# A change to a kernel

A Trainium2 kernel in Tile. Each change is traced through the code before it is run; then its result is given, and at the end why.

## The inputs

The reference program's inputs, by name, type and shape:

~~~text
x: float32 [16, 1024, 128]
adj: float32 [16, 1024, 1024]
nodemask: int32 [16, 1024]
L0_gnn_Wv: float32 [128, 128]
L0_gnn_bv: float32 [128]
L0_gnn_Wk: float32 [128, 128]
L0_gnn_bk: float32 [128]
L0_gnn_Wq: float32 [128, 128]
L0_gnn_bq: float32 [128]
L0_gnn_Wo: float32 [128, 128]
L0_gnn_bo: float32 [128]
L1_gnn_Wr1: float32 [128, 128]
L1_gnn_Wx1: float32 [128, 128]
L1_gnn_b1: float32 [128]
L1_gnn_g1: float32 [128]
L1_gnn_be1: float32 [128]
L1_gnn_Wr2: float32 [128, 128]
L1_gnn_Wx2: float32 [128, 128]
L1_gnn_b2: float32 [128]
L1_gnn_g2: float32 [128]
L1_gnn_be2: float32 [128]
L1_gnn_Wr3: float32 [128, 128]
L1_gnn_Wx3: float32 [128, 128]
L1_gnn_b3: float32 [128]
L1_gnn_g3: float32 [128]
L1_gnn_be3: float32 [128]
L1_gnn_Wl: float32 [384, 128]
L1_gnn_bl: float32 [128]
~~~

## The kernel

This version passes the check below. Parts that the changes do not touch are left out, as marked.

~~~python
from contextlib import ExitStack
import concourse.bass as bass
import concourse.tile as tile
from concourse import mybir
from concourse._compat import with_exitstack
F32 = mybir.dt.float32
BF = mybir.dt.bfloat16
H16 = mybir.dt.float16
I32 = mybir.dt.int32
AF = mybir.ActivationFunctionType
OP = mybir.AluOpType
AX = mybir.AxisListType
P = 128
# ... lines 14 to 20 left out
S = 2 * P
ITER = 7
# ... lines 23 to 26 left out
GROUP = 4
# ... lines 28 to 34 left out
def _advance(gen, n=1):
    for _ in range(n):
# ... lines 37 to 39 left out
class Clock:
    def __init__(self):
        self.now, self.queue = 0, []
    def later(self, n, fn):
        self.queue.append((self.now + n, fn))
# ... lines 45 to 50 left out
    def _run(self, is_due):
        due = sorted((q for q in self.queue if is_due(q[0])), key=lambda q: q[0])
        self.queue = [q for q in self.queue if not is_due(q[0])]
        for _, fn in due:
            fn()
class Dilation:
    def __init__(self, tc, adj, accT, ones, jp, identf, pool, psum, rows, rows_psum, clock):
# ... lines 58 to 71 left out
        self.after = const("d_after", [P, P], BF)
        nc.vector.tensor_scalar(self.after, jp, 0.0, None, op0=OP.is_lt)
        nc.vector.scalar_tensor_tensor(self.after, self.identb, BIG, self.after, op0=OP.mult, op1=OP.add)
# ... lines 75 to 78 left out
        self.half = const("d_half", [P, 1], BF)
        nc.vector.memset(self.half, 0.5)
        self.one_k = const("d_one_k", [P, 1])
        nc.vector.memset(self.one_k, -ONE_K)
        ii = const("d_ii", [P, S], I32)
        nc.gpsimd.iota(ii, pattern=[[1, S]], base=1, channel_multiplier=0)
        self.iota = const("d_iota", [P, S], H16)
# ... lines 86 to 96 left out
        self.neghalf = const("d_neghalf", [P, 1], BF)
        nc.vector.memset(self.neghalf, -0.5)
# ... lines 99 to 106 left out
        self.code = const("d_code", [P, B, S], H16)
# ... lines 108 to 184 left out
    def sort(self, b0):
        nc = self.nc
        small = lambda name, shape, dtype=F32: self.pool.tile(shape, dtype, name=name)
        both = slice(b0, b0 + 2)
        away = self.away[b0 // 2 % 2]
# ... lines 190 to 213 left out
        nc.vector.tensor_add(pos, pos, special)
        yield
        nc.vector.tensor_add(rank[:, :, 1, :], rank[:, :, 1, :], core)
        for i in range(2):
            nc.vector.tensor_sub(tmp, rank[:, :, i, :], pos)
            nc.vector.tensor_mul(tmp, tmp, kind[:, :, i, :])
            nc.vector.tensor_add(pos, pos, tmp)
            yield
        nc.vector.tensor_copy(self.slot[:, both, :], pos)
        nc.vector.tensor_add(tmp, kind[:, :, 0, :], kind[:, :, 1, :])
        pick = small("pick", [P, 2, NB])
        nc.vector.scalar_tensor_tensor(pick, pos, 1.0, tmp, op0=OP.add, op1=OP.mult)
        self.pick[b0] = pick
        yield
    def gather(self, b):
        nc = self.nc
        used = self.used[:, b:b + 1]
        onehot = self.pool.tile([P, NB, S], H16, name="onehot", bufs=1)
        for k in range(NB):
            nc.vector.tensor_scalar(onehot[:, k, :], self.iota, self.pick[b - b % 2][:, b % 2, k:k + 1], None, op0=OP.is_equal)
            if k % 2:
                yield
        pi = self.bank([P, 1], F32)
        for k in range(NB):
            nc.tensor.matmul(pi, onehot[:, k, :P], self.node16[:, k:k + 1], start=(k == 0), stop=(k == NB - 1))
        yield
        row = self.pool.tile([P, 1], I32, name="row")
        nc.vector.tensor_scalar(row, pi, float(b * N), None, op0=OP.add)
        rows = self.pool.tile([P, N], F32, name="rows", bufs=1)
        nc.gpsimd.indirect_dma_start(out=rows, out_offset=None, in_=self.adj.rearrange("b n m -> (b n) m"),
                                     in_offset=bass.IndirectOffsetOnAxis(ap=row[:, 0:1], axis=0))
        yield
        left = self.pool.tile([P, N], H16, name="left", bufs=1)
        nc.vector.tensor_tensor_scan(left[:, ::-1], rows[:, ::-1], rows[:, ::-1], 0.0, op0=OP.add, op1=OP.bypass)
        yield
        codes = self.pool.tile([P, N], H16, name="codes", bufs=1)
        nc.vector.scalar_tensor_tensor(codes, rows, 1023.0, left, op0=OP.mult, op1=OP.add)
        yield
        pt = self.bank([P, NB, P], H16)
        for k in range(NB):
            nc.tensor.transpose(pt[:, k, :], codes[:, k * P:(k + 1) * P], self.identh)
        yield
        turned = self.pool.tile([P, NB, P], H16, name="turned", bufs=1)
        for h in range(2):
            nc.scalar.activation(turned[:, 4 * h:4 * h + 4, :], pt[:, 4 * h:4 * h + 4, :], AF.Copy)
            yield
        pq = self.bank([P, S], F32)
        for k in range(NB):
            nc.tensor.matmul(pq, turned[:, k, :], onehot[:, k, :], start=(k == 0), stop=(k == NB - 1))
        yield
        dg = self.pool.tile([P, P], BF, name="dg")
        nc.vector.scalar_tensor_tensor(dg, pq[:, :P], used, self.identf, op0=OP.mult, op1=OP.mult,
                                       accum_out=self.dcode[:, b:b + 1])
        nc.vector.tensor_scalar(self.own[:, b, :], dg, 512.0, None, op0=OP.is_gt)
        nc.vector.scalar_tensor_tensor(self.code[:, b, :P], pq[:, :P], used, self.up, op0=OP.mult, op1=OP.mult)
        nc.scalar.activation(self.code[:, b, P:], pq[:, P:], AF.Copy, scale=used)
        yield
    def solve(self, b0, b1):
        nc = self.nc
        G, start = b1 - b0, b0
        small = lambda name, bufs=1: self.pool.tile([P, B], F32, name=name, bufs=bufs)[:, :G]
        base, even, past, skip, mid, half = (small(f"s{i}") for i in range(6))
        theta, hit = (self.pool.tile([P, GROUP], H16, name=n, bufs=1) for n in ("theta", "hit"))
        theta, hit = theta[:, :G], hit[:, :G]
        nc.vector.tensor_scalar(base, self.dcode[:, b0:b1], 0.5, -511.75, op0=OP.mult, op1=OP.add)
        y = base
        def thresholds(y):
            nc.vector.tensor_scalar(half, y, ROUND, ROUND, op0=OP.add, op1=OP.subtract)
            nc.vector.tensor_tensor(even, y, half, op=OP.is_lt)
            nc.vector.tensor_scalar(past, y, 5.0, 8192.0, op0=OP.is_lt, op1=OP.mult)
            yield
            nc.vector.scalar_tensor_tensor(skip, y, 5.0, even, op0=OP.is_gt, op1=OP.mult)
            nc.vector.scalar_tensor_tensor(mid, y, 0.5, past, op0=OP.is_gt, op1=OP.mult)
            nc.vector.scalar_tensor_tensor(theta, skip, 1023.5, mid, op0=OP.add, op1=OP.add)
            nc.vector.scalar_tensor_tensor(hit, half, 1024.0, past, op0=OP.add, op1=OP.add)
        def masks(b0, b1, width):
            G = b1 - b0
            m1, m2 = (self.pool.tile([P, GROUP, P] if width == P else [P, 1, width], BF, name=f"{n}_{width}",
                                     bufs=1 if width == P else 2)[:, :G] for n in ("m1", "m2"))
            code = self.code[:, b0:b1, :width]
# ... lines 294 to 322 stand in the diff
        yield from thresholds(y)
        yield
        thl, htl, um1, u = (small(f"t{i}") for i in range(4))
        nc.vector.tensor_scalar(um1, used, -4.0 * BIG, 5.0 * BIG - 1024.0, op0=OP.mult, op1=OP.add)
        nc.vector.tensor_add(thl, theta, um1)
        nc.vector.scalar_tensor_tensor(htl, half, BIG + 1.0, past, op0=OP.add, op1=OP.add)
        nc.vector.tensor_scalar(u, self.dcode[:, b0:b1], -1023.0, None, op0=OP.add)
        nc.vector.tensor_scalar(um1, self.dcode[:, b0:b1], -1024.0, None, op0=OP.add)
        slots = self.pool.tile([P, 2], F32, name="slots", bufs=1)
# ... lines 332 to 365 stand in the diff
            rd = self.pool.tile([P, 2], F32, name="rd")
            nc.vector.tensor_scalar(rd[:, 0:1], kd, 1.0, None, op0=OP.max)
            nc.vector.reciprocal(rd[:, 1:2], rd[:, 0:1])
# ... lines 369 to 375 stand in the diff
            nc.scalar.activation(self.accT[:, b, :], pt, AF.Copy)
            yield
    def verdict(self, nodemask, keep, recips):
        nc = self.nc
        good = self.pool.tile([P, 9], F32, name="good", bufs=1)
        nm = self.pool.tile([P, P], I32, name="nm", bufs=1)
        nc.sync.dma_start(nm, nodemask.rearrange("b (k i) -> (b k) i", i=P))
        yield
        wide = lambda: self.pool.tile([P, P], F32, name="wide", bufs=2)
        flat = lambda t: t.rearrange("p a b -> p (a b)")
        w = wide()
        nc.vector.tensor_add(w, flat(self.deg), flat(self.zeros))
        nc.vector.tensor_scalar(w, w, float(N), None, op0=OP.subtract)
        v = wide()
        nc.vector.tensor_mul(v, w, w)
        nc.vector.tensor_scalar(v, v, 0.25, None, op0=OP.is_lt)
        nc.vector.tensor_reduce(good[:, 0:1], v, axis=AX.X, op=OP.min)
        yield
        w = wide()
        nc.vector.tensor_scalar(w, flat(self.odd), 0.5, None, op0=OP.is_lt)
        v = wide()
        nc.vector.tensor_scalar(v, flat(self.diagonal), 0.5, None, op0=OP.is_gt)
        nc.vector.tensor_mul(w, w, v)
        nc.vector.tensor_reduce(good[:, 1:2], w, axis=AX.X, op=OP.min)
        yield
        for i, (src, limit, op) in enumerate(((self.sizes[:, :, 0], P + 0.5, OP.is_lt),
                                              (self.sizes[:, :, 1], S + 0.5, OP.is_lt), (self.moved, 0.5, OP.is_lt))):
            w = wide()
            nc.vector.tensor_scalar(w[:, :B], src, limit, None, op0=op)
            nc.vector.tensor_reduce(good[:, 2 + i:3 + i], w[:, :B], axis=AX.X, op=OP.min)
            yield
        w = wide()
        nc.vector.tensor_scalar(w, nm, 0.0, None, op0=OP.not_equal)
        v = wide()
        nc.vector.tensor_scalar(v, nm, 1.0, None, op0=OP.is_equal)
        nc.vector.tensor_mul(w, w, v)
        nc.vector.tensor_reduce(good[:, 5:6], w, axis=AX.X, op=OP.min)
        yield
        w = wide()
        nc.vector.tensor_scalar(w, flat(recips), 1e-37, None, op0=OP.is_gt)
        v = wide()
        nc.vector.tensor_scalar(v, flat(recips), 2.0, None, op0=OP.is_lt)
        nc.vector.tensor_mul(w, w, v)
        nc.vector.tensor_reduce(good[:, 6:7], w, axis=AX.X, op=OP.min)
        nc.vector.tensor_reduce(good[:, 7:8], good[:, 0:7], axis=AX.X, op=OP.min)
        bad = self.pool.tile([P, 1], BF, name="bad", bufs=1)
        nc.vector.tensor_scalar(bad, good[:, 7:8], -1.0, 1.0, op0=OP.mult, op1=OP.add)
        yield
        pb = self.bank([P, 1], F32)
        nc.tensor.matmul(pb, self.onesb, bad, start=True, stop=True)
        yield
        self.flag = keep.tile([P, 1], I32, name="flag")
        nc.vector.tensor_copy(self.flag, pb)
        yield
@with_exitstack
def gnn_kernel(ctx: ExitStack, tc: tile.TileContext, a, out):
    nc = tc.nc
    with tc.tile_pool(name="verdict", bufs=1) as vp:
        flag = fast(tc, a, out, vp)
        bad = nc.values_load(flag[0:1, 0:1])
    tc.strict_bb_all_engine_barrier()
    with tc.If(bad > 0):
        general(tc, a, out)
@with_exitstack
def fast(ctx: ExitStack, tc: tile.TileContext, a, out, vp):
    nc = tc.nc
    x_in, adj = a["x"], a["adj"]
    ctx.enter_context(tc.manual_schedule())
    consts = ctx.enter_context(tc.tile_pool(name="consts", bufs=1))
    dram = ctx.enter_context(tc.tile_pool(name="dram", bufs=1, space=bass.MemoryType.DRAM))
    x2_d = [dram.tile([N, XW], F32, name=f"x2_d{b}") for b in range(B)]
    jp = consts.tile([P, P], I32, name="jp")
    nc.gpsimd.iota(jp, pattern=[[1, P]], base=0, channel_multiplier=-1)
    identf = consts.tile([P, P], F32, name="identf")
    nc.vector.tensor_scalar(identf, jp, 0.0, None, op0=OP.is_equal)
    eps = consts.tile([P, 1], F32, name="eps")
    nc.vector.memset(eps, EPS)
    full = consts.tile([P, P], BF, name="full")
    nc.vector.memset(full, 1.0)
    def apart(d, own, *others):
# ... lines 456 to 550 left out
    with ExitStack() as s1:
        att = s1.enter_context(tc.tile_pool(name="att", bufs=2))
        aps = s1.enter_context(tc.tile_pool(name="aps", bufs=2, space=PSUM))
# ... lines 554 to 561 left out
        def project(b):
            xt = X[b]
            hn = att.tile([P, NB, D], F32, name="hn", bufs=1)
            hT = att.tile([P, N], F32, name="hT", bufs=1)
            at = dict(name="pm", bufs=1) if b else dict(name="ps", bufs=2)
            ln = att.tile([P, 2, NB // 2, 2], F32, name="ln")
            engine = nc.gpsimd if b else nc.vector
            yield from moments(xt, att, ln[:, 0], ln[:, 1], engine)
            yield from normalize(engine, hn, xt, ln[:, 0], ln[:, 1])
            yield from transposed(hn, hT, lambda: aps, at["name"], at["bufs"])
            Q[b] = att.tile([P, N], F32, name="qT")
            K[b] = att.tile([P, N], F32, name="kT")
            vT = att.tile([P, N], F32, name="hn", bufs=1)
            V[b] = att.tile([P, NB, D + 1], F32, name="vw")
            nc.vector.memset(V[b][:, :, D], 1.0)
            for w, bias, o in ((wq, bq, Q[b]), (wk, bk, K[b]), (wv, bv, vT)):
                if o is vT:
                    at = dict(name="pm", bufs=1)
                for g in range(2):
                    pp = aps.tile([P, 512], F32, **at)
                    nc.tensor.matmul(pp, w, hT[:, 512 * g:512 * g + 512], start=True, stop=True)
                    later(1, lambda g=g, pp=pp, bias=bias, o=o: nc.scalar.activation(
                        o[:, 512 * g:512 * g + 512], pp, AF.Relu, bias=bias))
                    yield
            for g in range(2):
                pp = aps.tile([P, 4, P], F32, **at)
                for k in range(4):
                    j = 4 * g + k
                    nc.tensor.matmul(pp[:, k, :], vT[:, j * P:(j + 1) * P], wo, start=True, stop=True)
                later(1, lambda g=g, pp=pp: nc.vector.tensor_add(V[b][:, 4 * g:4 * g + 4, :D], pp,
                                                                 bo[:, None, :].to_broadcast([P, 4, P])))
                yield
        def norms_of_x2(b, small):
            halves = lambda c: X[b][:, :, c].rearrange("p (a t) -> p a t", t=2)
            yield from moments(X[b], small, halves(D + 1), halves(D + 2))
        def scores(b, g, k):
            p = aps.tile([P, 512], F32, name="ps")
            c = slice(512 * g, 512 * g + 512)
            nc.tensor.matmul(p, K[b][:, k * P:(k + 1) * P], Q[b][:, c], start=True, stop=True)
            e = att.tile([P, 512], F32, name="e", bufs=16)
            later(1, lambda: nc.scalar.activation(e, p, AF.Exp))
            later(2, lambda: nc.vector.tensor_mul(e, e, AB_[b][:, k, c]))
            return e
        pairs = {}
        def values(b, g, E, i, part):
            q = 4 * g + i
            if q % 2 == 0 and part == 0:
                pairs[b] = aps.tile([P, 2, D + 1], F32, name="po")
            po = pairs[b]
            for k in range(2 * part, 2 * part + 2):
                nc.tensor.matmul(po[:, q % 2, :], E[k][:, i * P:(i + 1) * P], V[b][:, k, :], start=(k == 0),
                                 stop=(k == NB - 1))
            if part < 3 or q % 2 == 0:
                return
            o = att.tile([P, 2, D], F32, name="o")
            rec = recips[:, b, q - 1:q + 1]
            x = X[b][:, q - 1:q + 1, :D]
            later(1, lambda: nc.vector.reciprocal(rec, po[:, :, D]))
            for h in range(2):
                later(2 + h, lambda h=h: nc.scalar.activation(o[:, h, :], po[:, h, :D], AF.Relu, scale=rec[:, h:h + 1]))
            later(5, lambda: nc.vector.tensor_add(x, x, o))
        def store(b):
            for k in range(NB):
                scatter(x2_d[b], dil.slot[:, b, k:k + 1], X[b][:, k, :], f"x2_{b}")
                yield
            X.pop(b)
        every = lambda first, n, by: [first + by * j for j in range(n)]
        AT_PROJECT = [m + every(m[4] + 4, 4, 1) + every(m[4] + 12, 10, 3)
                      for m in ([1, 9, 14, 15, 16], [0, 1, 3, 5, 6])]
        AT_LOAD = every(1, 2 * NB, 3)
        AT_BOUND = [[0] + [first + 3 * (j // 2) + j % 2 for j in range(2 * NB)] for first in (9, 3)]
        AT_MIRRORS = ([20, 23, 29, 33, 35, 39, 42, 44], [13, 16, 19, 22, 25, 29, 33, 41])
        AT_SORT = [27, 29, 31, 32, 33, 35, 36]
        AT_GATHER = ([37, 38, 39, 41, 44, 45, 51, 55, 59, 60, 61, 65, 66],
                     [68, 69, 70, 71, 74, 75, 81, 85, 89, 90, 91, 93, 94])
        AT_NORMS = ([30, 57, 67, 68, 71], [42, 44, 58, 67, 70])
        AT_STORE = every(75, NB, 2)
        LAST_NORMS, LAST_STORE = [42, 44, 46, 48, 50], every(54, NB, 2)
        agenda = []
        gathering = {}
# ... lines 642 to 648 stand in the diff
                late = lambda ticks: [TICKS // 2 + t // 2 for t in ticks]
                plan(values0, start, [3, 6, 9, 12])
            else:
                late = lambda ticks: ticks
            plan(dil.bound(i), start, late(AT_BOUND[odd]))
            plan(dil.mirrors(i), start, late(AT_MIRRORS[odd]))
            if i + 1 < B:
                plan(project(i + 1), start, late(AT_PROJECT[odd]))
                plan(load_adj(i + 1), start, late(AT_LOAD))
            if odd:
                plan(dil.sort(i - 1), start, AT_SORT)
                for b, ticks in zip((i - 1, i), AT_GATHER):
                    gathering[b] = dil.gather(b)
                    plan(gathering[b], start, ticks)
            if i:
                last = i == B - 1
                plan(norms_of_x2(i - 1, att), start, LAST_NORMS if last else AT_NORMS[odd])
                plan(store(i - 1), start, LAST_STORE if last else AT_STORE)
            for b0, b1, t0, t1 in GROUPS:
                if t0 // TICKS == i:
                    n = solve_pieces(b0, b1)
                    plan(dil.solve(b0, b1), 0, [t0 + j * (t1 - t0) // n for j in range(n)])
        AB_ = {}
        def load_adj(b):
            g = dil.load(b)
            next(g)
            AB_[b] = dil.A[b][0]
            yield
            yield from g
        load_x(0)
        first = load_adj(0)
        _advance(first, 4)
        wq, wk, wv, wo = (load_const("w_" + n, [P, P], a[n]) for n in ("L0_gnn_Wq", "L0_gnn_Wk", "L0_gnn_Wv", "L0_gnn_Wo"))
        bq, bk, bv = (column("L0_gnn_b" + n) for n in "qkv")
        bo = row_all("L0_gnn_bo")
        load_x(1)
        some = att.tile([P, 4 * P], F32, name="e", bufs=16)
        nc.gpsimd.memset(some, 1.0)
        idle = aps.tile([P, 4 * P], F32, name="pm", bufs=1)
        for _ in range(6):
            nc.tensor.matmul(idle, identf, some, start=True, stop=True)
        values0 = project(0)
        for _ in range(5 + 4 + 2 + 4):
            next(values0)
            clock.tick()
        clock.flush()
        _advance(first, 2)
        prev = None
        tick = 0
        def pace():
            nonlocal tick
            clock.tick()
            for gen, ticks in agenda:
                while ticks and ticks[0] <= tick:
                    ticks.pop(0)
                    _advance(gen)
            tick += 1
        def step(i):
            nonlocal prev
            plan_step(i)
            for g in range(2):
                E = []
                for k in range(NB):
                    E.append(scores(i, g, k))
                    if i == 0 and g == 0:
                        _advance(first, 2)
                    pace()
                    for h in range(2):
                        if prev:
                            values(*prev, k // 2, k % 2 * 2 + h)
                        pace()
                prev = (i, g, E)
        XT = {}
        def load_x2(b):
            XT[b] = xpool.tile([P, NB, XW], F32, name="xt")
            nc.sync.dma_start(XT[b], x2_d[b].rearrange("(k p) d -> p k d", p=P))
        for i in range(B):
            if i + 2 < B:
                load_x(i + 2)
            if i == B - 1:
# ... lines 729 to 748 left out
        def enter(b):
# ... lines 750 to 754 left out
            def parts():
                yield from normalize(nc.vector if b < 2 else nc.gpsimd, hn, xt, halves(D + 1), halves(D + 2))
                yield from transposed(hn, hT, lambda: ps, "pt", 2)
# ... lines 758 to 775 left out
    def last_of_dilation():
        for part in range(13 - gather_left, 13):
            next(gathering[B - 1])
            for _ in range(1 + GATHER_IDLE.get(part, 0)):
                yield
        yield from dil.solve(LAST, B)
    def last_stores():
        yield from norms_of_x2(B - 1, work)
        yield from store(B - 1)
# ... lines 785 to 794 left out
    def flags(b0):
        group = slice(b0, b0 + GROUP)
        t = mark_of[b0 // GROUP % 2]
# ... lines 798 to 897 left out
    def batchnorm(k, weights):
# ... lines 899 to 904 left out
        for i, w in enumerate(weights):
            t = few.tile([P, P], F32, name=f"ws{i}", bufs=2)
            nc.scalar.activation(t, w, AF.Copy, scale=m[:, 4:5])
            scaled.append(t)
# ... lines 909 to 930 left out
    with tc.tile_pool(name="ps1", bufs=2, space=PSUM, reuse_waits="tile") as ps:
        for _ in H[0][1]:
# ... lines 933 to 939 left out
        def beside1():
# ... lines 941 to 947 left out
            if tick // 8 in (2, 5, 8) and tick % 8 < 5:
                if tick % 8 == 0:
                    marking.append(flags(GROUP * (tick // 24)))
# ... lines 951 to 971 left out
        marking.append(flags(LAST))
# ... lines 973 to 981 left out
    with big:
# ... lines 983 to 1014 left out
        with tc.tile_pool(name="w3", bufs=3, reuse_waits="tile") as own:
# ... lines 1016 to 1035 left out
            def scatter_rows(b, y):
                for k in range(NB):
                    waiting.append((ticks3 + 2, lambda k=k: scatter(y_d[b], nodes[:, b, k:k + 1], y[:, k, :], f"y_{b}")))
# ... lines 1039 to 1056 left out
            for _ in turn(*prev):
# ... lines 1058 to 1082 left out
        def final(b, h):
            first = [final_half(h, g) for g in range(2)] if b == order[0] else None
            for g in range(2):
                pz = first[g] if first else final_half(h, g)
                nc.tensor.matmul(pz, full, bias, start=False, stop=True)
                half = rows_z(b)[:, 4 * g:4 * g + 4, :]
                add(half, half, pz)
                if b in STAY:
                    for k in range(4 * g, 4 * g + 4):
                        waiting.append((ticks3 + 3, lambda k=k: scatter_out(b, k)))
# ... lines 1093 to 1121 left out
def general(ctx: ExitStack, tc: tile.TileContext, a, out):
# ... lines 1123 to 1129 left out
    adjT_d = [[dram.tile([P, NB, 512], F32, name=f"adjT_d{b}_{h}") for h in range(2)] for b in range(B)]
# ... lines 1131 to 1186 left out
    with ExitStack() as s1:
# ... lines 1188 to 1191 left out
        aps = s1.enter_context(tc.tile_pool(name="aps", bufs=2, space=bass.MemoryType.PSUM))
# ... lines 1193 to 1299 left out
        def attention():
# ... lines 1301 to 1308 left out
            for b in range(B):
# ... lines 1310 to 1314 left out
                yield from layernorm_T(xt, hn, hT, att, aps, "pm")
# ... lines 1316 to 1332 left out
                E, S = {}, {}
                def scores(q):
# ... lines 1335 to 1339 left out
                    for g in range(2):
# ... lines 1341 to 1343 left out
                        ps.append(p)
# ... lines 1345 to 1357 left out
                    E[q], S[q] = lg, m
                def values(q):
                    lg, m = E.pop(q), S.pop(q)
# ... lines 1361 to 1381 left out
                for q in range(NB + 1):
                    if q < NB:
                        yield from scores(q)
                    if q:
                        yield from values(q - 1)
# ... lines 1387 to 1391 left out
        for i, _ in enumerate(dilation()):
# ... lines 1393 to 1397 left out
    with ExitStack() as s2:
# ... lines 1399 to 1448 left out
        with ExitStack() as s3:
# ... lines 1450 to 1466 left out
            for b in range(B):
# ... lines 1468 to 1472 left out
                for _ in layernorm_T(xt, hn, hT, r1, psw, "pm"):
# ... lines 1474 to 1593 left out
def kernel(**inputs):
    import numpy as np
    import concourse.bacc as bacc
    from concourse.bass_utils import run_bass_kernel_spmd
# ... lines 1598 to 1609 left out
~~~

## The check

Each version is built for the chip and then run in the instruction-level simulator with its race detector on. The run must end, and the outputs must be finite and agree with the reference within bounds. A version can fail by a data race, a semaphore race, a deadlock, NaN or inf, wrong values, a read of memory that it has not written, or a refusal by the build. The simulator fills memory that was never written with NaN and refuses most reads of bytes that still belong to an earlier tile. Tile gives a tile its slot at its first write; tiles of one tag take their slots in the order in which the code first writes them, while other ready work may be reordered; a deadlock over slots is found when the kernel is built.

## Change 1, to the kernel above

~~~diff
--- before.py
+++ after.py
@@ -294,29 +294,34 @@
             for m, t, op in ((m1, theta, OP.is_gt), (m2, hit, OP.is_equal)):
                 t = t[:, b0 - start:b1 - start, None].to_broadcast([P, G, width])
                 nc.vector.tensor_tensor(m, code, t, op=op)
+                yield m
+        def removed(b):
+            m, m2 = masks(b, b + 1, S)
+            nc.vector.tensor_sub(m, m, m2)
+            return m
+        def idle(n):
+            for _ in range(n):
                 yield
-            return m1, m2
         for it in range(ITER):
             nc.vector.tensor_scalar(past, y, 5.0, 8192.0, op0=OP.is_lt, op1=OP.mult)
             nc.vector.tensor_add(skip, y, past)
             nc.vector.tensor_scalar(hit, skip, ROUND, ROUND - 1024.0, op0=OP.add, op1=OP.subtract)
-            yield
             nc.vector.scalar_tensor_tensor(even, skip, 1024.0, hit, op0=OP.add, op1=OP.is_lt)
             nc.vector.scalar_tensor_tensor(theta, even, 1023.5, past, op0=OP.add, op1=OP.add)
             yield
-            m1, m2 = yield from masks(b0, b1, P)
-            yield
-            yield
+            m = []
+            for t in masks(b0, b1, P):
+                m.append(t)
+                yield
+            yield from idle(4)
             py = self.bank([P, B], F32, own=True)
             for g in range(G):
-                nc.tensor.matmul(py[:, g:g + 1], m1[:, g, :], self.half, start=True, stop=False)
-                nc.tensor.matmul(py[:, g:g + 1], m2[:, g, :], self.neghalf, start=False, stop=True)
-            yield
-            yield
+                nc.tensor.matmul(py[:, g:g + 1], m[0][:, g, :], self.half, start=True, stop=False)
+                nc.tensor.matmul(py[:, g:g + 1], m[1][:, g, :], self.neghalf, start=False, stop=True)
+            yield from idle(2)
             new = small("y", 2)
             nc.vector.tensor_add(new, base, py[:, :G])
             last, y = y, new
-            yield
         used = self.used[:, b0:b1]
         nc.vector.tensor_tensor(half, last, y, op=OP.not_equal)
         nc.vector.tensor_mul(self.moved[:, b0:b1], half, used)
@@ -332,34 +337,30 @@
         nc.vector.tensor_scalar(slots[:, 0:1], self.node[:, 0:1], 0.0, None, op0=OP.add)
         nc.vector.tensor_scalar(slots[:, 1:2], self.node[:, 0:1], float(P), None, op0=OP.add)
         yield
+        m = removed(b0)
+        yield from idle(4)
         for b in range(b0, b1):
             g = b - b0
-            m, m2 = yield from masks(b, b + 1, S)
-            nc.vector.tensor_sub(m, m, m2)
-            yield
-            yield
             po = self.bank([P, 2 + 2 * P], F32, own=True)
             for s in range(2):
                 nc.tensor.matmul(po[:, s:s + 1], m[:, 0, s * P:(s + 1) * P], self.half, start=True, stop=True)
             pl = po[:, 2:2 + P]
             nc.tensor.matmul(pl, m[:, 0, :P], self.after, start=True, stop=False)
             nc.tensor.matmul(pl, self.own[:, b, :], self.after, start=False, stop=True)
-            yield
+            yield from idle(2)
             valid = self.pool.tile([P, 2], F32, name="valid")
             nc.vector.tensor_scalar(valid, slots, self.sizes[:, b, 1:2], None, op0=OP.is_lt)
             nc.vector.tensor_sub(valid[:, 0:1], valid[:, 0:1], self.used[:, b:b + 1])
             nc.vector.scalar_tensor_tensor(self.ones[:, b, :], po[:, :2], 0.25, valid, op0=OP.is_lt, op1=OP.mult)
             low, l2 = (self.pool.tile([P, P], BF, name=f"low{i}") for i in range(2))
             nc.vector.tensor_scalar(low, pl, um1[:, g:g + 1], thl[:, g:g + 1], op0=OP.add, op1=OP.is_gt)
-            yield
             nc.vector.tensor_scalar(l2, pl, u[:, g:g + 1], htl[:, g:g + 1], op0=OP.add, op1=OP.is_equal)
             nc.vector.tensor_sub(low, low, l2)
-            yield
-            yield
+            yield from idle(4)
             pa = po[:, 2 + P:]
             nc.tensor.matmul(pa, low, self.identb, start=True, stop=False)
             nc.tensor.matmul(pa, self.identb, low, start=False, stop=True)
-            yield
+            yield from idle(2)
             acc = self.pool.tile([P, P], F32, name="acc")
             kd = self.kept_deg[:, b:b + 1]
             nc.vector.scalar_tensor_tensor(acc, pa, 1.0, self.onesf, op0=OP.min, op1=OP.mult, accum_out=kd)
@@ -369,7 +370,8 @@
             nc.vector.tensor_scalar(acc, acc, rd[:, 1:2], None, op0=OP.mult)
             nc.vector.scalar_tensor_tensor(acc, self.identf, self.ones[:, b, 0:1], acc, op0=OP.mult, op1=OP.add)
             yield
-            yield
+            m = removed(b + 1) if b + 1 < b1 else None
+            yield from idle(3)
             pt = self.bank([P, P], F32, own=True)
             nc.tensor.transpose(pt, acc, self.identf)
             yield
@@ -642,7 +644,7 @@
         def plan(gen, start, ticks):
             agenda.append((gen, [start + t for t in ticks]))
         def solve_pieces(b0, b1):
-            return 9 * ITER + 3 + 13 * (b1 - b0)
+            return 9 * ITER + 7 + 14 * (b1 - b0)
         def plan_step(i):
             start, odd = i * TICKS, i % 2
             if i == 0:
~~~

### Trace

1. The diff, in order.
 - `masks` becomes a generator that yields each mask. New `removed(b)` unpacks it at width S and subtracts in place, and new `idle(n)` yields n times. Tags are `m1_128`, `m2_128`, `m1_256`, `m2_256`.
 - Iteration body: yields move, masks are collected in list `m`, and `py` matmuls read `m[0]` and `m[1]`.
 - Tail: `removed(b0)` comes before the loop over b. Yields around `po`, `low`, `l2` and `pa` are regrouped.
 - `removed(b + 1)` is emitted after `acc` and before `pt`.
 - `solve_pieces` goes from `9 * ITER + 3 + 13 * G` to `9 * ITER + 7 + 14 * G`.

2. Is the unpacking `m, m2 = masks(b, b + 1, S)` legal? The loop in `masks` runs over two triples and yields once per triple, so the unpack receives m1, then m2, and the third request ends the generator. Both `tensor_tensor` instructions are emitted before the subtract. The m1/m2 tuple is built when the body first runs. Exactly two values arrive.

3. Scope of names. `masks` has its own `b0`, `b1`, `G`, `m`, `t`, while `start` is the outer `b0`. For b = start + 2, `theta[:, 2:3, None]` broadcasts to [P, 1, 256] and `code` is `self.code[:, b:b+1, :256]`; the shapes agree. `removed` has a local `m`. In `solve`, `m` is first a list, then a tile, then None after the last b. Nothing reads None: at b = b1 - 1 it is assigned and the loop ends.

4. Iteration body, trip 0. One piece emits `base`, `past`, `skip`, `hit`, `even`, `theta`, all on the Vector engine, then one yield. `for t in masks(b0, b1, P)` emits m1 and yields, emits m2 and yields, then gives four idles. Matmuls for g = 0..G-1 read m[0][:, g, :] with start and m[1][:, g, :] with stop, the same operands in the same order. Two idles, then `new = base + py`. Trip 1 begins in that same piece with `past` computed from the new `y`, which was just emitted. The data dependency is visible to Tile through the tile, so the missing yield drops no wait.

5. Slots over the iterations. `m1_128` has one buffer: trip 1's first write comes after trip 0's matmuls in program order, so the old tile's readers stand earlier. `y` has two. At trip 2 `new` takes trip 0's slot; trip 0's tile was read as `y` by trip 1's `past`, `skip` and `half`-free chain, all emitted before. After trip 6, `last` is trip 5's tile and `y` is trip 6's. Both are live in the two slots for `not_equal`.

6. Correction to step 5: `half` is not written in the iterations at all; `past` and `skip` are the readers of `y`. The conclusion about slots stands.

7. Does solve read `code` too early, now that the first mask comes one piece sooner? The gather's last piece writes `dcode[:, b:b+1]`, `own`, and both halves of `code` together. Solve's piece 0 already reads `dcode[:, b0:b1]` for `base`, before and after the change. The first mask read follows that, so an order that satisfies `base` satisfies the masks.

8. Count of pieces, old: per iteration 1 + 1 + 2 + 2 + 2 + 1 = 9. Middle: one in `thresholds`, one after it, one after `slots` = 3. Per b: 2 + 2 + 1 + 1 + 2 + 1 + 2 + 1 + 1 = 13. That matches the old constant.
 New: per iteration 1 + 2 + 4 + 2 = 9. Middle: 3 + idle(4) = 7. Per b: idle 2, 4, 2, then 1 + 3, then 1 after the transpose and 1 after the activation = 14. For G = 4 this is 63 + 7 + 56 = 126, equal to the constant. The 126th advance stops at the yield after the last `accT` copy, so everything is emitted.

9. Placement on ticks. Pieces land at `t0 + j * (t1 - t0) // n`; with j = n - 1 the last stays below t1 for n = 118 and for n = 126. One group's work thus cannot newly spill past its t1, where a following solve might first write the one-buffer tags `s0`..`s5`, `theta`, `hit`. The GROUPS table is left out.

10. Tail masks. `m1_256` and `m2_256` have two buffers each. For b0, `removed` writes slot 0 and the matmuls of `po[:, s:s+1]` and the first `pl` matmul read it. After `acc` of b0, `removed(b0+1)` writes slot 1. `removed(b0+2)` reuses slot 0, whose PE readers were emitted a full trip before. The write carries a wait on PE progress that needs nothing later on the Vector queue: those matmuls need only m, `own`, constants and a free bank. No cycle forms.

11. Are `theta` and `hit` still the final ones at `removed(b0+1)`? They are last written in `thresholds(y)`; `thl`, `htl`, `um1`, `u` are other tiles, and the loop over b writes neither. `m` is in place in `tensor_sub(m, m, m2)`: same element in and out, bf16 values 0 or 1, and exact.

12. PSUM. `po` is 258 fp32 = 1032 bytes, inside a 2 KiB bank. `pl` is read by `low` and `l2` before `pa`'s start=True matmul in program order. The Trainium skill's PSUM page says `first_mm` clears bits, not data, over the bank; the two `po` columns and `pl` are closed groups by then, so nothing is lost. Tile serializes same-bank accesses of PE and Vector. `pt` is taken after `acc` has read `pa`, so even one own bank suffices. `removed(b + 1)` touches SBUF only, so it holds no bank.

13. `low` and `l2` now share a piece. `l2` reads `pl`, `u`, `htl`; the subtract follows both. The transpose of `acc` still follows the `acc` chain, and the new mask instructions between them write neither `acc` nor `rd`.

14. The last group runs through `yield from dil.solve(LAST, B)`, with no piece constant there. If G = 4 it needs 8 more steps. Whether its driver drains it before `accT` of that group is read, or before a pool closes, lies in lines left out. No printed line gives a fixed count.

15. Weighing. Every count, slot rotation and name closes on printed lines. The riskiest new access is the early write of the width-256 mask for b + 1 while trip b is unfinished. It is closed by `bufs=1 if width == P else 2` and by the matmuls on the old mask standing earlier in program order. The residual risk is the unseen driver of the last group. The forecast is a pass.

Verdict before the run: it passes the check (chance of passing: 88 in 100).

### Result

The version passed the check. It also gave the right result on a Trainium2 chip.

## Why change 1 passed

A near version read memory that it had not written, or went out of bounds:

~~~text
RuntimeError: Attempt to read data for sbuf tensor accT_89 (id: 10) accessed memory that's uninitialized
~~~

From that version to this one:

~~~diff
--- before.py
+++ after.py
@@ -645,5 +645,5 @@
             agenda.append((gen, [start + t for t in ticks]))
         def solve_pieces(b0, b1):
-            return 9 * ITER + 6 + 14 * (b1 - b0)
+            return 9 * ITER + 7 + 14 * (b1 - b0)
         def plan_step(i):
             start, odd = i * TICKS, i % 2
~~~

`plan` turns each planned `dil.solve(b0, b1)` into `n` ticks, and each due tick calls `_advance(gen)` once. `n` must therefore be no smaller than the number of the generator's yields, because the last piece emits `nc.scalar.activation(self.accT[:, b, :], pt, AF.Copy)`.

The changed code yields 1 + 2 + 4 + 2 = 9 times per iteration. The middle yields 3 + 4 = 7 times, counting the new `yield from idle(4)` after `removed(b0)`. Each b yields 2 + 4 + 2 + 1 + 3 + 1 + 1 = 14 times. `return 9 * ITER + 7 + 14 * (b1 - b0)` matches, which makes 126 for a group of 4.

The near version returned one less, 125 for such a group. Its last advance stops at the yield after `nc.tensor.transpose(pt, acc, self.identf)`, so the copy for the group's last b is never emitted. The message names `accT_89` as uninitialized, which fits that missing write. Which planned group was read first is not named; likely any of them would do.

This rule comes from the code, and the message confirms it. The moved masks hold because `removed(b + 1)` is emitted after trip b's matmuls on `m`.

The trace in hindsight. The forecast was right. Step 8 decided it: it recounted 9, 7 and 14 against the constant and placed the 126th advance just past the last `accT` copy, the very write that the near version loses. Step 5 spoke loosely of a `half`-free chain as a reader of `y`, and step 6 put that right; Step 9 rested on the left-out GROUPS table for the real ticks, though its bound below `t1` follows from the printed formula. Step 14 left open how the last group is drained. The passing run settles that for the simulator, and the right result on the chip settles it there.

To carry over. When yields are added to or moved in a generator that is advanced a fixed number of times, recount them per loop and in total against that number, and check that the final advance emits the last write a later reader needs.
